# Moving the read-back DMAs of the transposed hidden blocks (`read_hidT`) from the SP queue to the ACT queue

A Trainium2 kernel in raw Bass, reviewed for correctness before it was run.

## The reference

~~~python
import numpy as np
import jax
import jax.numpy as jnp
def _softmax(x, axis=-1):
    return jax.nn.softmax(x, axis=axis)
def _gelu(x):
    return jax.nn.gelu(x, approximate=True)
def _silu(x):
    return jax.nn.silu(x)
def _sigmoid(x):
    return jax.nn.sigmoid(x)
def _layernorm(x, axis=-1, eps=1e-05):
    m = jnp.mean(x, axis=axis, keepdims=True)
    v = jnp.var(x, axis=axis, keepdims=True)
    return (x - m) / jnp.sqrt(v + eps)
def _scatter_add(tgt, idx, src, axis=0):
    return tgt.at[idx].add(src)
def _segment_sum(src, seg, n):
    return jax.ops.segment_sum(src, seg, n)
kernel_name = 'mk_cond_resid_d4_seqx_r4_b1aca9'
def setup_inputs(seed: int=0):
    np.random.seed(seed)
    _w = jnp.asarray
    def _rec_inputs():
        import jax
        import jax.numpy as jnp
        _rk = jax.random.key(seed)
        x = 7.22e-05 + 1 * jax.random.normal(jax.random.fold_in(_rk, 1), (64, 64, 256), jnp.float32)
        _lenS = 64 - jax.random.randint(jax.random.fold_in(_rk, 7), (64,), 0, max(1, 64 // 4) + 1, jnp.int32)
        _lenS2 = 64 - jax.random.randint(jax.random.fold_in(_rk, 8), (64,), 0, max(1, 64 // 4) + 1, jnp.int32)
        cond_8 = -0.104238 + 1.01173 * jax.random.normal(jax.random.fold_in(_rk, 11), (64, 8), jnp.float32)
        return (x, cond_8)
    x, cond_8 = _rec_inputs()
    def _L0_cond_setup():
        import jax, jax.numpy as jnp
        import numpy as np
        TOP_K = 2
        NUM_MOE_LAYERS = 12
        def _gemma_mlp(x, gate_w, up_w, down_w):
            g = jnp.einsum('bsh,hi->bsi', x, gate_w)
            u = jnp.einsum('bsh,hi->bsi', x, up_w)
            return jnp.einsum('bsi,ih->bsh', jax.nn.gelu(g, approximate=True) * u, down_w)
        key = jax.random.key(seed)
        ks = jax.random.split(key, 8)
        B, S, H, I, E = (32, 64, 256, 1024, 8)
        std = 0.02
        return {'x': jax.random.normal(ks[0], (B, S, H), jnp.float32), 'router_logits': jax.random.normal(ks[1], (B, E), jnp.float32), 'skill_gate': jax.random.normal(ks[2], (E, H, I), jnp.float32) * std, 'skill_up': jax.random.normal(ks[3], (E, H, I), jnp.float32) * std, 'skill_down': jax.random.normal(ks[4], (E, I, H), jnp.float32) * std, 'shared_gate': jax.random.normal(ks[5], (H, I), jnp.float32) * std, 'shared_up': jax.random.normal(ks[6], (H, I), jnp.float32) * std, 'shared_down': jax.random.normal(ks[7], (I, H), jnp.float32) * std}
    _L0_cond_all = _L0_cond_setup()
    _L0_cond_in = {k: v for k, v in _L0_cond_all.items() if k in ('skill_gate', 'skill_up', 'skill_down', 'shared_gate', 'shared_up', 'shared_down')}
    del _L0_cond_all
    def _L1_cond_setup():
        import jax, jax.numpy as jnp
        import numpy as np
        key = jax.random.key(seed)
        k1, k2, k3, k4, k5 = jax.random.split(key, 5)
        B, N, T, O, G = (32, 64, 256, 256, 8)
        x = jax.random.normal(k1, (B, N, T), dtype=jnp.float32)
        y = jax.random.uniform(k2, (B, G), dtype=jnp.float32)
        weight = jax.random.normal(k3, (G, O, T), dtype=jnp.float32) * (1.0 / np.sqrt(T))
        mask = jax.random.uniform(k4, (O, T), dtype=jnp.float32)
        bias = jax.random.normal(k5, (O,), dtype=jnp.float32)
        return {'x': x, 'y': y, 'weight': weight, 'mask': mask, 'bias': bias}
    _L1_cond_all = _L1_cond_setup()
    _L1_cond_in = {k: v for k, v in _L1_cond_all.items() if k in ('weight', 'mask', 'bias')}
    del _L1_cond_all
    def _L2_cond_setup():
        import jax, jax.numpy as jnp
        import numpy as np
        R = 16
        ALPHA = 32.0
        SCALING = ALPHA / R
        key = jax.random.key(seed)
        ks = jax.random.split(key, 6)
        B, T, C, O, E = (16, 375, 256, 256, 8)
        x = jax.random.normal(ks[0], (B, T, C), dtype=jnp.float32)
        w = jax.random.uniform(ks[1], (B, E), dtype=jnp.float32)
        W_base = jax.random.normal(ks[2], (O, C), dtype=jnp.float32) * 0.02
        b_base = jax.random.normal(ks[3], (O,), dtype=jnp.float32) * 0.02
        As = jax.random.normal(ks[4], (E, R, C), dtype=jnp.float32) * 0.02
        Bs = jax.random.normal(ks[5], (E, O, R), dtype=jnp.float32) * 0.02
        return {'x': x, 'w': w, 'W_base': W_base, 'b_base': b_base, 'As': As, 'Bs': Bs}
    _L2_cond_all = _L2_cond_setup()
    _L2_cond_in = {k: v for k, v in _L2_cond_all.items() if k in ('W_base', 'b_base', 'As', 'Bs')}
    del _L2_cond_all
    def _L3_cond_setup():
        import jax, jax.numpy as jnp
        import numpy as np
        B, S, D = (16, 512, 256)
        E, H = (8, 512)
        key = jax.random.key(seed)
        ks = jax.random.split(key, 8)
        scale = 0.02
        x = jax.random.normal(ks[0], (B, S, D), dtype=jnp.float32)
        opcode_onehot = jax.random.uniform(ks[1], (B, E), dtype=jnp.float32)
        W_up = jax.random.normal(ks[2], (E, H, D), dtype=jnp.float32) * scale
        b_up = jnp.zeros((E, H), dtype=jnp.float32)
        W_gate = jax.random.normal(ks[3], (E, H, D), dtype=jnp.float32) * scale
        b_gate = jnp.zeros((E, H), dtype=jnp.float32)
        W_down = jax.random.normal(ks[4], (E, D, H), dtype=jnp.float32) * scale
        b_down = jnp.zeros((E, D), dtype=jnp.float32)
        return {'x': x, 'opcode_onehot': opcode_onehot, 'W_up': W_up, 'b_up': b_up, 'W_gate': W_gate, 'b_gate': b_gate, 'W_down': W_down, 'b_down': b_down}
    _L3_cond_all = _L3_cond_setup()
    _L3_cond_in = {k: v for k, v in _L3_cond_all.items() if k in ('W_up', 'b_up', 'W_gate', 'b_gate', 'W_down', 'b_down')}
    del _L3_cond_all
    return {'x': x, 'cond_8': cond_8, 'L0_cond_skill_gate': _L0_cond_in['skill_gate'], 'L0_cond_skill_up': _L0_cond_in['skill_up'], 'L0_cond_skill_down': _L0_cond_in['skill_down'], 'L0_cond_shared_gate': _L0_cond_in['shared_gate'], 'L0_cond_shared_up': _L0_cond_in['shared_up'], 'L0_cond_shared_down': _L0_cond_in['shared_down'], 'L1_cond_weight': _L1_cond_in['weight'], 'L1_cond_mask': _L1_cond_in['mask'], 'L1_cond_bias': _L1_cond_in['bias'], 'L2_cond_W_base': _L2_cond_in['W_base'], 'L2_cond_b_base': _L2_cond_in['b_base'], 'L2_cond_As': _L2_cond_in['As'], 'L2_cond_Bs': _L2_cond_in['Bs'], 'L3_cond_W_up': _L3_cond_in['W_up'], 'L3_cond_b_up': _L3_cond_in['b_up'], 'L3_cond_W_gate': _L3_cond_in['W_gate'], 'L3_cond_b_gate': _L3_cond_in['b_gate'], 'L3_cond_W_down': _L3_cond_in['W_down'], 'L3_cond_b_down': _L3_cond_in['b_down']}
def reference(x, cond_8, L0_cond_skill_gate, L0_cond_skill_up, L0_cond_skill_down, L0_cond_shared_gate, L0_cond_shared_up, L0_cond_shared_down, L1_cond_weight, L1_cond_mask, L1_cond_bias, L2_cond_W_base, L2_cond_b_base, L2_cond_As, L2_cond_Bs, L3_cond_W_up, L3_cond_b_up, L3_cond_W_gate, L3_cond_b_gate, L3_cond_W_down, L3_cond_b_down):
    import jax
    import jax.numpy as jnp
    def _L0_cond_ref(x, router_logits, skill_gate, skill_up, skill_down, shared_gate, shared_up, shared_down):
        import jax, jax.numpy as jnp
        import numpy as np
        TOP_K = 2
        NUM_MOE_LAYERS = 12
        def _gemma_mlp(x, gate_w, up_w, down_w):
            g = jnp.einsum('bsh,hi->bsi', x, gate_w)
            u = jnp.einsum('bsh,hi->bsi', x, up_w)
            return jnp.einsum('bsi,ih->bsh', jax.nn.gelu(g, approximate=True) * u, down_w)
        B = x.shape[0]
        E = skill_gate.shape[0]
        rw = jax.nn.softmax(router_logits.astype(jnp.float32), axis=-1)
        w, sel = jax.lax.top_k(rw, TOP_K)
        w = w / w.sum(axis=-1, keepdims=True)
        w = w.astype(x.dtype)
        scale = 1.0 / NUM_MOE_LAYERS
        w = scale * w + (1.0 - scale) * jax.lax.stop_gradient(w)
        dense_w = jnp.zeros((B, E), x.dtype).at[jnp.arange(B)[:, None], sel].add(w)
        def step(acc, params):
            g, u, d, we = params
            return (acc + we[:, None, None] * _gemma_mlp(x, g, u, d), None)
        out, _ = jax.lax.scan(step, jnp.zeros_like(x), (skill_gate, skill_up, skill_down, dense_w.T))
        out = out + _gemma_mlp(x, shared_gate, shared_up, shared_down)
        return out
    def _L1_cond_ref(x, y, weight, mask, bias):
        import jax, jax.numpy as jnp
        import numpy as np
        masked_w = weight * mask[None, :, :]
        w_bot = jnp.einsum('bg,got->bot', y, masked_w)
        return jnp.einsum('bnt,bot->bno', x, w_bot) + bias
    def _L2_cond_ref(x, w, W_base, b_base, As, Bs):
        import jax, jax.numpy as jnp
        import numpy as np
        R = 16
        ALPHA = 32.0
        SCALING = ALPHA / R
        out = jnp.einsum('btc,oc->bto', x, W_base) + b_base
        h = jnp.einsum('btc,erc->bter', x, As)
        lora = jnp.einsum('bter,eor,be->bto', h, Bs, w)
        return out + lora * SCALING
    def _L3_cond_ref(x, opcode_onehot, W_up, b_up, W_gate, b_gate, W_down, b_down):
        import jax, jax.numpy as jnp
        import numpy as np
        B, S, D = (16, 512, 256)
        E, H = (8, 512)
        expert = jnp.argmax(opcode_onehot, axis=-1)
        wu, bu = (W_up[expert], b_up[expert])
        wg, bg = (W_gate[expert], b_gate[expert])
        wd, bd = (W_down[expert], b_down[expert])
        up = jnp.einsum('bsd,bhd->bsh', x, wu) + bu[:, None, :]
        gate = jnp.einsum('bsd,bhd->bsh', x, wg) + bg[:, None, :]
        hidden = jax.nn.silu(up) * gate
        out = jnp.einsum('bsh,bdh->bsd', hidden, wd) + bd[:, None, :]
        return out
    x = x + _L0_cond_ref(x, cond_8, L0_cond_skill_gate, L0_cond_skill_up, L0_cond_skill_down, L0_cond_shared_gate, L0_cond_shared_up, L0_cond_shared_down)
    x = x + _L1_cond_ref(x, cond_8, L1_cond_weight, L1_cond_mask, L1_cond_bias)
    x = x + _L2_cond_ref(x, cond_8, L2_cond_W_base, L2_cond_b_base, L2_cond_As, L2_cond_Bs)
    x = x + _L3_cond_ref(x, cond_8, L3_cond_W_up, L3_cond_b_up, L3_cond_W_gate, L3_cond_b_gate, L3_cond_W_down, L3_cond_b_down)
    return x
_drawn_inputs = setup_inputs
def setup_inputs(seed=0):
    import zlib
    import numpy as np
    out = dict(_drawn_inputs(seed))
    spreads = {'L3_cond_b_up': (0.0, 0.8), 'L3_cond_b_gate': (0.0, 0.8), 'L3_cond_b_down': (0.0, 0.1)}
    factors = {'L2_cond_b_base': 7.118}
    for name, (base, spread) in spreads.items():
        noise = np.random.default_rng([zlib.crc32(name.encode()), seed]).standard_normal(out[name].shape)
        drawn = base * np.exp(spread * noise) if base else spread * noise
        out[name] = jnp.asarray(drawn.astype(out[name].dtype))
    for name, factor in factors.items():
        out[name] = (out[name] * factor).astype(out[name].dtype)
    return out
~~~

## The kernel before

This version passed the check below.

Parts that the change does not touch are left out, as marked.

~~~python
from collections import namedtuple
from contextlib import ExitStack
import concourse.bass as bass
from concourse import mybir
F32 = mybir.dt.float32
F32R = mybir.dt.float32r
I32 = mybir.dt.int32
ALU = mybir.AluOpType
ACT = mybir.ActivationFunctionType
AX = mybir.AxisListType
P = 128
NB, S, D = 64, 64, 256
E = 8
DC = D // P
I0, I3 = 1024, 512
R, ALPHA = 16, 32.0
NSH = NB // 2
NMIXED0 = E // 2
FULL0 = NB - NMIXED0
NR0 = FULL0 + 2 * NMIXED0
FIRST = 4
EARLY = 16
LATE = NSH - EARLY
UE, UL = EARLY // 2, LATE // 2
NU = NSH // 2
S0, S1 = EARLY, EARLY + NR0
WPIECES = 16
WFIRST = 6
NSTAGE = 4
# ... lines 30 to 33 left out
SLOTS = SLOTS0 + SLOTS3
PIECE = 1024
NRAW = 3
# ... lines 37 to 40 left out
MAT = PIECE
SPARE = MAT + 4 * PIECE
NBIAS = 2 * I3 + D
E_GAP, BIAS_GAP = 5, 7
BSLOTS = NBIAS // D
NRESULT = 4
NGATHER = G3 // NMIXED3
MIXED = NGATHER - 1
BODY = NR0 // NMIXED0 - 1
HALVES = (4, 12)
TOP_SCALE = 1.0 / 12
WARM_UP = 12
DMA_RING = 6144
Place = namedtuple("Place", "full half mixed stored")
def place_at(m, k):
# ... lines 56 to 58 left out
    return Place(2 + (BODY - 2) * m + k - past, HALVES.index(k) if k in HALVES else None, m, stored)
def place(s):
    return place_at((s - 2) // BODY, (s - 2) % BODY)
FIRST_TWO = place(0), place(1)
LAST_TWO = place(NR0 - 2), place(NR0 - 1)
def build(nc, x, xT, cond, condT, w0, w1, mask, b1, w2, b2, w3, b3, out):
    mixes = nc.dram_tensor("mixes", (WPIECES, P, NU * P), F32, kind="Internal").ap()
    x3 = nc.dram_tensor("x3", (NB, S, D), F32, kind="Internal").ap()
    chosen_rows = nc.dram_tensor("chosen_rows", (NB, P, D), F32, kind="Internal").ap()
    squares = nc.dram_tensor("squares", (2, 2, P, I0 // 2), F32, kind="Internal").ap()
    with ExitStack() as ctx:
        def sb(name, shape, dt=F32):
            return ctx.enter_context(nc.sbuf_tensor(name, shape, dt))
        def sem(name):
            return ctx.enter_context(nc.semaphore(name))
        acc = sb("acc", [P, NB, D])
        W = sb("W", [P, 2, 2 * EXP0], F32R)
        Wh, Wl = W[:, 0, :], W[:, 1, :]
        raw = sb("raw", [P, NRAW, PIECE])
        RS = sb("RS", [P, 4096], F32R)
        FS = sb("FS", [P, 2560])
# ... lines 80 to 99 left out
        XSET = [RS[:, at:at + 1024] for at in (0, 3072)]
# ... lines 101 to 130 left out
        square = [X1[:, :], acc[:, NSH + 25:NSH + 27, :].rearrange("p a d -> p (a d)")]
        hidT = [hid, [routing[:, I0 // 2 * h:I0 // 2 * (h + 1)] for h in range(2)]]
        chosen_out = [acc[:, NSH + 29 + r, :] for r in range(2)]
        chosen_in = [[acc[:, 56 + 4 * b + 2 * w:58 + 4 * b + 2 * w, :] for w in range(2)] for b in range(2)]
# ... lines 135 to 150 left out
        bank = [ctx.enter_context(nc.psum_tensor(f"bank{k}", [P, 512], F32)) for k in range(8)]
# ... lines 152 to 190 left out
        squared = sem("squared")
        square_out = [sem(f"square_out{h}") for h in range(2)]
        hidT_in = [[sem(f"hidT_in{p}{h}") for h in range(2)] for p in range(2)]
        down_done, acc_done, add_step = sem("down_done"), sem("acc_done"), sem("add_step")
        join_step, late_step, x1_done, t1_done = sem("join_step"), sem("late_step"), sem("x1_done"), sem("t1_done")
# ... lines 196 to 229 left out
        def turned_hid(p, h):
            return hidT[p][h].rearrange("p (a k t) -> p k a t", a=4, k=4)
        def turned_mixed(p, h, c):
            return hidT[p][h].rearrange("p (a x) -> p a x", a=4)[:, :, 32 * c:32 * (c + 1)]
        block = ctx.enter_context(nc.Block())
        @block.sync
        def _(sp):
# ... lines 237 to 278 left out
                load_x(g, g % 2)
                home_x(g - 2)
            def load_skill(g, p, at):
                slot = 2 * at.full if at.half is None else 2 * FULL0 + 2 * at.mixed
                batches = table_values(sp, source[0:1, bass.ds(slot, 2)], NB - 1)
                sp.wait_ge(xl_done, g - 1)
                load_x(g, p, batches)
            def store_chosen(g, r, at):
                sp.wait_ge(acc_done, g + 1)
                f = at.full if at.half is None else FULL0 + at.mixed
                sp.dma_start(chosen_rows[bass.ds(f, 1)].rearrange("a p d -> (a p) d"), chosen_out[r])\
                    .then_inc(stored[r], 16)
            def load_mixed0(m, half, pieces, free):
                experts = table_values(sp, chosen_mixed0[0:1, bass.ds(2 * m, 2)], E)
                sp.wait_ge(acc_done, free)
                for k in pieces:
                    i, e = k // 2, experts[k % 2]
                    sp.dma_start(mixed0_w[k], w0[bass.ds(e, 1), :, (3 * half + i) * PIECE:(3 * half + i + 1) * PIECE]
                                 .rearrange("a p n -> p (a n)")).then_inc(mixed0_in[i], 16)
            def load_chosen(n, u, buffer, after=None, last=()):
                slots = [s for i in range(4)
                         for s in table_values(sp, slots_of[0:1, bass.ds(8 * u + 2 * i, 2)], SLOTS0 - 1)]
                if after is not None:
                    sp.wait_ge(x1_done, after)
                for r, at in enumerate(last):
                    sp.wait_ge(stored[r], 16 * at.stored)
                for i in range(4):
                    for w in range(2):
                        sp.dma_start(chosen_in[buffer][w][S * (i % 2):S * (i % 2) + S, i // 2, :],
                                     chosen_rows.rearrange("f (j s) d -> (f j) s d", j=2)[bass.ds(slots[2 * i + w], 1)]
                                     .rearrange("a s d -> (a s) d")).then_inc(chosen_rows_in[buffer], 16)
            for g in range(4, WFIRST + 4):
                load_shared(g)
            for n in range(0, WPIECES - 4, 4):
                g = WFIRST + n // 2 + 4
                spill(n)
                spill(n + 1)
                load_shared(g)
                spill(n + 2)
                load_shared(g + 1)
                spill(n + 3)
            spill(WPIECES - 4)
            spill(WPIECES - 3)
            sp.wait_ge(tables_ready, 1)
            load_skill(S0, 0, FIRST_TWO[0])
            spill(WPIECES - 2)
            load_skill(S0 + 1, 1, FIRST_TWO[1])
            for pair in range(EARLY - 2, NU):
                home_x(pair)
            spill(WPIECES - 1)
            def read_hidT(s, p, h, at):
                n = P if at.half is None else S
                sp.wait_ge(square_out[h], 16 * s + 16)
                sp.dma_start(hidT[p][h].rearrange("p (a x) -> p a x", a=4)[:, :, 0:n],
                             squares[p, h].rearrange("(a i) (g x) -> (i g) a x", a=4, g=4)[:, :, 0:n])\
                    .then_inc(hidT_in[p][h], 16)
            for k in range(NSTAGE):
                sp.wait_ge(spilled[k], 16 * WPIECES // NSTAGE)
            load_skill(S0 + 2, 0, place_at(0, 0))
            read_hidT(0, 0, 0, FIRST_TWO[0])
            load_skill(S0 + 3, 1, place_at(0, 1))
            read_hidT(0, 0, 1, FIRST_TWO[0])
            read_hidT(1, 1, 0, FIRST_TWO[1])
            with sp.Fori(0, NMIXED0) as m:
                for k in range(BODY):
                    s, p = 2 + BODY * m + k, k % 2
                    at, before = place_at(m, k), place_at(m, k - 1)
                    load_skill(S0 + s + 2, p, place_at(m, k + 2))
                    read_hidT(s - 1, 1 - p, 1, before)
                    if k < HALVES[0] + 1:
                        load_mixed0(m, 0, ((0, 1), (2,), (3,), (4,), (5,))[k], S0 + BODY * m)
                    elif HALVES[0] + 3 <= k < HALVES[0] + 8:
                        load_mixed0(m, 1, ((0, 1), (2,), (3,), (4,), (5,))[k - HALVES[0] - 3],
                                    S0 + BODY * m + HALVES[0] + 3)
                    read_hidT(s, p, 0, at)
                    if place_at(m, k - 2).half != 0:
                        store_chosen(S0 + s - 2, p, place_at(m, k - 2))
            def load_late(t, ks=(0, 1)):
                for k in ks:
                    sp.wait_ge(xl_done, S1 + 2 * t + k - 1)
                    load_x(EARLY + 2 * t + k, k)
            def store_x3(n, u):
                sp.wait_ge(x3_done, 2 * n + 2)
                sp.dma_start(x3.rearrange("(u t j) s d -> u (j s) t d", t=2, j=2)[bass.ds(u, 1)]
                             .rearrange("a p t d -> p (a t) d"),
                             x3out.rearrange("p (t d) -> p t d", t=2)).then_inc(x3_stored, 16)
            load_late(0, (0,))
            read_hidT(NR0 - 3, 1, 1, place(NR0 - 3))
            read_hidT(NR0 - 2, 0, 0, LAST_TWO[0])
            load_late(0, (1,))
            store_chosen(S1 - 4, 0, place(NR0 - 4))
            read_hidT(NR0 - 2, 0, 1, LAST_TWO[0])
            read_hidT(NR0 - 1, 1, 0, LAST_TWO[1])
            read_hidT(NR0 - 1, 1, 1, LAST_TWO[1])
            store_chosen(S1 - 3, 1, place(NR0 - 3))
            load_late(1)
            load_chosen(0, 0, 0, last=LAST_TWO)
            store_chosen(S1 - 2, 0, LAST_TWO[0])
            for dst, src in ((b12, b1), (b2s, b2)):
                sp.dma_start(dst, src.rearrange("(a d) -> a d", a=1).broadcast_to([P, D])).then_inc(biases_in, 16)
            for c in range(DC):
                sp.dma_start(b1c[:, c:c + 1], b1[P * c:P * (c + 1)].rearrange("(p a) -> p a", a=1))\
                    .then_inc(biases_in, 16)
            sp.wait_ge(down_done, 2 * S1)
            load_mix(0, 0)
            store_chosen(S1 - 1, 1, LAST_TWO[1])
            for r in range(2):
                sp.wait_ge(stored[r], 16 * LAST_TWO[r].stored + 16)
            load_chosen(1, 1, 1)
            load_mix(1, 1)
            load_late(2)
            load_chosen(2, UE, 0, after=1)
            load_mix(UE, 0, after=2)
            load_chosen(3, 2, 1, after=2)
            store_x3(0, 0)
            load_mix(2, 1, after=4)
            load_chosen(4, UE + 1, 0, after=3)
            store_x3(1, 1)
            load_mix(UE + 1, 0, after=6)
            with sp.Fori(2, UL - 1) as k:
                load_late(k + 1)
                load_chosen(2 * k + 1, k + 1, 1, after=2 * k)
                store_x3(2 * k - 2, UE - 2 + k)
                load_mix(k + 1, 1, after=4 * k)
                load_chosen(2 * k + 2, UE + k, 0, after=2 * k + 1)
                store_x3(2 * k - 1, k)
                load_mix(UE + k, 0, after=4 * k + 2)
            def load_bias3():
                for e in range(E):
                    sp.dma_start(acc[:, bias_rows(e):bias_rows(e) + BSLOTS, :].rearrange("p a d -> p (a d)"),
                                 b3[e:e + 1].broadcast_to([P, NBIAS])).then_inc(bias3_in, 16)
            load_chosen(NU - 1, NU - 1, 1, after=NU - 2)
            store_x3(2 * UL - 4, UE + UL - 3)
            load_mix(NU - 1, 1, after=4 * UL - 4)
            sp.wait_ge(x1_done, NU - 2)
            load_bias3()
            store_x3(2 * UL - 3, UL - 1)
            store_x3(2 * UL - 2, UE + UL - 2)
            def gather(r, q, after=None):
                batches = table_values(sp, source[0:1, bass.ds(SLOTS0 + first_slot(r, q), 2)], NB - 1)
                if after is not None:
                    sp.wait_ge(x3_stored, 16 * after)
                for j, b in enumerate(batches):
                    sp.dma_start(gathered[q][S * j:S * (j + 1), :], x3[bass.ds(b, 1)].rearrange("a s d -> (a s) d"))\
# ... lines 423 to 465 left out
        def _(pool):
# ... lines 467 to 530 left out
            def w0_piece(e, i):
                return w0[bass.ds(e, 1), :, i * PIECE:(i + 1) * PIECE].rearrange("a p n -> p (a n)")
            before = [64, 64, 128]
            def expert(turn, slot, this, after=None, end=None, stacks=False):
                if end is not None:
                    pool.wait_ge(add_step, end)
                for i in range(6):
                    k = i % NRAW
                    if stacks and i == 4:
                        for b in range(2):
                            pool.wait_ge(mixed_in[b], 2 * WPIECES)
                    pool.wait_ge(raw_in[k], before[k] + 32 * turn + 16 * (i // NRAW) + 16)
                    split(k, slot * EXP0 + i * PIECE, split_step, 12 * turn + 2 * i)
                    if i < NRAW:
# ... lines 545 to 563 left out
            expert(E, 1, 0, end=pool.value_load(end0[0:1, E - 2:E - 1], min_val=1, max_val=FULL0))
            at_raw = [before[k] + 32 * (E + 1) for k in range(NRAW)]
            load(2, w2)
            pool.wait_ge(down_done, 2 * S1)
# ... lines 568 to 598 left out
        def _(pe):
# ... lines 600 to 627 left out
            SHARED, SHARED_LATE = -1, E
# ... lines 629 to 780 left out
            def down_chosen(s, h, e):
                if place(s).half is None:
                    down(S0 + s, s % 2, h, e, 2 * (S0 + s) + h)
                else:
                    down_mixed(S0 + s, s % 2, place(s), h)
            def load_expert_at(s):
                return load_expert(place(s)) if place(s).half is None else None
            def chosen_group(s):
                g, p, at, before = S0 + s, s % 2, place(s), None
                e = load_expert_at(s)
                for h in range(2):
# ... lines 792 to 795 left out
                if s > 1:
                    before = load_expert_at(s - 2)
                for h in range(2):
                    if s == 0:
                        down_shared(g - 2, 2 + h)
                    elif s > 1:
                        down_chosen(s - 2, h, before)
            def group(g, p, n=3, e=None, before=None, xset=1):
                up_gate(g, p, 0, e, 2 * g, first=n < 1, xset=xset)
                if n > 0:
                    turn(1, 2 * g - 1, first=n < 2)
                    down(g - 1, 1 - p, 0, before, 2 * g - 2, first=n < 3)
                up_gate(g, p, 1, e, 2 * g + 1, first=n < 1, xset=xset)
                if n == 2:
                    pe.wait_ge(route_read, 1)
                turn(0, 2 * g, first=n < 1)
                if n > 0:
                    down(g - 1, 1 - p, 1, before, 2 * g - 1, first=n < 3)
            pe.wait_ge(consts_made, 2)
            with pe.Fori(0, WARM_UP):
                pe.matmul(out_ps[1][:, 0:P], ident[:, :], ident[:, :], start=True, stop=True)
            group(0, 0, n=0, e=SHARED, xset=0)
            group(1, 1, n=1, e=SHARED, before=SHARED, xset=0)
            route_counts_()
            group(2, 0, n=2, e=SHARED, before=SHARED, xset=0)
            group(3, 1, e=SHARED, before=SHARED, xset=0)
            route_sums_()
            pair_shared(FIRST, 1, first=True)
# ... lines 824 to 828 left out
            pe.wait_ge(tables_ready, 1)
            for s in range(NR0):
                chosen_group(s)
            def token(k):
# ... lines 833 to 900 left out
            up_gate_late(0, 0, 0)
            last = load_expert_at(NR0 - 2)
            for h in range(2):
                down_chosen(NR0 - 2, h, last)
            up_gate_late(0, 0, 1)
            last = load_expert_at(NR0 - 1)
            down_chosen(NR0 - 1, 0, last)
            up_gate_late(0, 0, 2)
            down_chosen(NR0 - 1, 1, last)
            down_late(0, 0, first=True)
            turn_x1(0, first=True)
# ... lines 912 to 1008 left out
            def down3(r, q, e):
# ... lines 1010 to 1027 left out
                mm.then_inc(down3_done, 1)
            def step3(r, q, before=True, after=True, after2=True, first=False, e_before=None):
                i = NGATHER * r + q
                if before:
                    down3(*step_at(r - 1, q - 1 + NGATHER), e_before)
                if after:
# ... lines 1034 to 1040 left out
                return e_before
            turn_x3(0, 0, first=True)
            lora(NU - 1)
            up_gate3(0, 0, load_expert3(0, 0))
            pe.wait_ge(x3_done, 2 * NU)
            prime(out3_ps[1][:, 0:D]).then_inc(primed, 1)
            turn_x3(1, 1)
            e = step3(0, 0, before=False, first=True)
            for q in range(1, 4):
                e = step3(0, q, e_before=e)
            down3(0, 3, e)
            with pe.Fori(0, NMIXED3 - 1) as ring:
                for k in range(NGATHER):
                    r, q = step_at(ring, 4 + k)
                    e = step3(r, q, before=k > 0, e_before=e)
                down3(ring + 1, 3, e)
            for q in range(4, NGATHER):
                e = step3(NMIXED3 - 1, q, before=q > 4, after=q < NGATHER - 1, after2=q < NGATHER - 2, e_before=e)
            down3(NMIXED3 - 1, MIXED, e)
        @block.scalar
        def _(act):
            act.wait_ge(route_max, 1)
            act.activation(small[:, 32:40], condt, ACT.Exp, bias=small[:, 17:18],
                           accum_out=small[:, 18:19]).then_inc(route_exp, 1)
            act.activation(small[:, 323:324], condt[:, 0:1], ACT.Gelu_apprx_tanh)
            def split_x(g, p, free=None, xset=1, mixed=False):
                act.wait_ge(xraw_in[p], 16 * (g - p) + 32)
                if free is not None:
                    act.wait_ge(up_done, free)
                if mixed:
                    act.activation(xm[:, 0:P].rearrange("p (j s) -> p j s", j=2), raw_by_depth(p)[:, 0], ACT.Copy).then_inc(xh_done, 1)
                    return
                act.activation(by_depth(xh[xset][p]), raw_by_depth(p), ACT.Copy).then_inc(xh_done, 1)
            def gelu(h, n2, first=False, n=512, squares=None):
                act.wait_ge(gate_done, n2 + 1)
                if squares is not None:
                    act.wait_ge(squared, squares)
                elif not first:
                    act.wait_ge(hid_done, n2 - 1)
                act.activation(gl[h][:, 0:n], gate_ps[h][:, 0:n], ACT.Gelu_apprx_tanh).then_inc(gelu_done, 1)
            def hidden_hi(h, n2, first=False):
                act.wait_ge(turn_done, n2 + 1)
                if not first:
                    act.wait_ge(down_done, n2 - 1)
                act.activation(hh[h], turn_ps[h][:, :], ACT.Copy).then_inc(hh_done, 1)
            def write_square(s, p, h, at):
                n = P if at.half is None else S
                act.wait_ge(squared, 2 * s + h + 1)
                act.dma_start(squares[p, h].rearrange("p (g x) -> p g x", g=4)[:, :, 0:n],
                             square[h][:, 0:4 * n].rearrange("p (g x) -> p g x", g=4)).then_inc(square_out[h], 16)
            def hidden_hi_chosen(s, p, h, at):
                act.wait_ge(hidT_in[p][h], 8 * (s - p) + 16)
                act.wait_ge(down_done, 2 * (S0 + s) + h - 1)
                if at.half is None:
                    act.activation(by_chunk(turn_ps[h][:, :]), turned_hid(p, h), ACT.Copy)
                    act.activation(by_chunk(hh[h]), turned_hid(p, h), ACT.Copy).then_inc(hh_done, 1)
                else:
                    act.activation(hm[h][:, 0:P].rearrange("p (a t) -> p a t", a=4), turned_mixed(p, h, 0), ACT.Copy)\
                        .then_inc(hh_done, 1)
            def hidden_hi_shared(h, n2):
                act.wait_ge(hid_done, n2 + 1)
                act.wait_ge(down_done, n2 - 1)
                act.activation(hh[h], hid[h], ACT.Copy).then_inc(hh_done, 1)
            def stack(n):
                k, here = n // 2 % 2, half_rows(n)
                act.wait_ge(masked, n // 2 + 1)
                if n >= 4:
                    act.wait_ge(mixed_in[1], 2 * (n - 4) + 2)
                act.activation(stacked[n % 4][here, :], raw[here, k, :], ACT.Copy).then_inc(stack_hi, 1)
            def mix_out(s):
                n, half = s // 2, s % 2
                act.wait_ge(mixed_in[0], s + 1)
                if half == 0 and n >= NSTAGE:
                    act.wait_ge(spilled[n % NSTAGE], 16 * (n // NSTAGE))
                dst = staged[n % NSTAGE].rearrange("p (b q r) -> p q b r", q=8, r=4)[:, 4 * half:4 * half + 2]
                act.activation(dst, mix_ps[0].rearrange("p (q b r) -> p q b r", q=2, r=4), ACT.Copy)\
                    .then_inc(mixed_out[0], 1)
            def pair_shared(g, xset, first=False, last=False, mixes_from=None):
                def mix(i):
                    if mixes_from is not None:
                        mix_out(mixes_from + i)
                        if i % 2 == 1 and (mixes_from + i) // 2 + 4 < WPIECES:
                            stack((mixes_from + i) // 2 + 4)
                    elif first and i % 2 == 1:
                        stack(i // 2)
                gelu(0, 2 * g)
                mix(0)
                if first:
                    hidden_hi(1, 2 * g - 1)
                else:
                    hidden_hi_shared(1, 2 * g - 1)
                mix(1)
                for p in range(1 if last else 2):
                    split_x(g + 2 + p, p, free=2 * g, xset=1 - xset)
                for q in range(1, 4):
                    gelu(q % 2, 2 * g + q)
                    mix(2 * q)
                    hidden_hi_shared((q - 1) % 2, 2 * g + q - 1)
                    mix(2 * q + 1)
            def chosen_group(s, p, at, before_at, after_at):
                g, n = S0 + s, 512 if at.half is None else D
                gelu(0, 2 * g, n=n, squares=None if isinstance(s, int) and s == 0 else 2 * s - 1)
                if before_at is None:
                    hidden_hi_shared(1, 2 * g - 1)
                if after_at is None:
                    for k in range(2):
                        split_x(g + 1 + k, k, xset=0)
                else:
                    split_x(g + 1, 1 - p, free=2 * g, mixed=after_at.half is not None)
                write_square(s, p, 0, at)
                gelu(1, 2 * g + 1, n=n, squares=None if isinstance(s, int) and s == 0 else 2 * s)
                if before_at is not None:
                    hidden_hi_chosen(s - 1, 1 - p, 0, before_at)
                write_square(s, p, 1, at)
                if before_at is not None:
                    hidden_hi_chosen(s - 1, 1 - p, 1, before_at)
            def group(g, p, n=3, after=1, xset=1):
                gelu(0, 2 * g, first=n < 1)
                if n > 0:
                    hidden_hi(1, 2 * g - 1, first=n < 2)
                if after == 1:
                    split_x(g + 1, 1 - p, free=None if n < 1 else 2 * g, xset=xset)
                elif after == 2:
                    for k in range(2):
                        split_x(g + 1 + k, k, xset=xset)
                gelu(1, 2 * g + 1, first=n < 1)
                hidden_hi(0, 2 * g, first=n < 1)
            def first_piece(i):
                act.wait_ge(first_in[i], 16)
                act.activation(Wh[:, i * PIECE:(i + 1) * PIECE], first_raw[i], ACT.Copy).then_inc(first_hi, 1)
            first_piece(0)
            split_x(0, 0, xset=0)
            for i in (1, 3, 4):
                first_piece(i)
            gelu(0, 0, first=True)
            first_piece(2)
            split_x(1, 1, xset=0)
            first_piece(5)
            gelu(1, 1, first=True)
            hidden_hi(0, 0, first=True)
            group(1, 1, n=1, xset=0)
            group(2, 0, xset=0)
            group(3, 1, after=2)
            pair_shared(FIRST, 1, first=True)
            for i, g in enumerate(range(WFIRST, EARLY - 2, 2)):
                pair_shared(g, i % 2, mixes_from=8 * i)
            pair_shared(EARLY - 2, 0, last=True)
            chosen_group(0, 0, FIRST_TWO[0], None, FIRST_TWO[1])
            chosen_group(1, 1, FIRST_TWO[1], FIRST_TWO[0], place(2))
            with act.Fori(0, NMIXED0) as m:
                for k in range(BODY):
                    chosen_group(2 + BODY * m + k, k % 2, place_at(m, k), place_at(m, k - 1), place_at(m, k + 1))
            chosen_group(NR0 - 2, 0, LAST_TWO[0], place(NR0 - 3), LAST_TWO[1])
            chosen_group(NR0 - 1, 1, LAST_TWO[1], LAST_TWO[0], None)
            def hi(arrived, count, dst, src, done, free=None, freed=None):
                act.wait_ge(arrived, count)
                if free is not None:
                    act.wait_ge(free, freed)
                act.activation(dst, src, ACT.Copy).then_inc(done, 1)
            def gelu_late(k, q, squares=None):
                gelu(q % 2, 2 * (S1 + 2 * k) + q, squares=squares)
            def hidden_hi_late(k, q):
                hidden_hi_shared(q % 2, 2 * (S1 + 2 * k) + q)
            def split_unit(k, xset):
                for p in range(2):
                    split_x(S1 + 2 * k + p, p, free=2 * (S1 + 2 * k - 2), xset=xset)
            halves = (slice(0, S), slice(S, P))
            def x1_out(n):
                act.wait_ge(t1_done, n + 1)
                act.activation(X1[:, :], side_ps[:, :], ACT.Copy).then_inc(x1t_done, 1)
            def x2_hi(n):
                act.wait_ge(t2_done, n + 1)
                for c in range(DC):
                    op = act.activation(x2h[:, 2 * P * c:2 * P * (c + 1)], turn2_ps[:, 2 * P * c:2 * P * (c + 1)],
                                        ACT.Identity, bias=b1c[:, c:c + 1])
                op.then_inc(x2h_done, 1)
            def ranks_hi(n):
                for pair in range(2):
                    act.wait_ge(turnr_done, 2 * n + pair + 1)
                    act.activation(rsplit[0][:, P * pair:P * (pair + 1)], low_ps[pair][:, 3 * P:4 * P], ACT.Copy)\
                        .then_inc(rh_done, 1)
            gelu_late(0, 0, squares=2 * NR0 - 1)
            hidden_hi_chosen(NR0 - 1, 1, 0, LAST_TWO[1])
            gelu_late(0, 1, squares=2 * NR0)
            hidden_hi_chosen(NR0 - 1, 1, 1, LAST_TWO[1])
            hidden_hi_late(0, 0)
            gelu_late(0, 2)
            hidden_hi_late(0, 1)
            x1_out(0)
            split_unit(1, 1)
            gelu_late(0, 3)
            hidden_hi_late(0, 2)
            act.wait_ge(biases_in, 64)
            x2_hi(0)
            hidden_hi_late(0, 3)
            gelu_late(1, 0)
            def unit(k, xset, last=False):
                n = 2 * k - 1
                ranks_hi(n - 1)
                x1_out(n)
                hidden_hi_late(k, 0)
                gelu_late(k, 1)
                hidden_hi_late(k, 1)
                x2_hi(n)
                if not last:
                    split_unit(k + 1, 1 - xset)
                gelu_late(k, 2)
                ranks_hi(n)
                x1_out(n + 1)
                hidden_hi_late(k, 2)
                gelu_late(k, 3)
                hidden_hi_late(k, 3)
                x2_hi(n + 1)
                if not last:
                    gelu_late(k + 1, 0)
            unit(1, 1)
            with act.Fori(1, UL // 2 - 1) as two:
                unit(2 * two, 0)
                unit(2 * two + 1, 1)
            unit(UL - 2, 0)
            unit(UL - 1, 1, last=True)
            x1_out(NU - 1)
            ranks_hi(NU - 2)
            def bias_starts(r, q):
                slot = first_slot(r, q)
                return table_values(act, bias_at[0:1, bass.ds(slot, 2 if q == MIXED else 1)], bias_rows(E - 1))
            def bias_in_psum(starts, ps, part, slots, done):
                for j, at in enumerate(starts):
                    rows_ = slice(0, P) if len(starts) == 1 else halves[j]
                    op = act.activation(ps[rows_, 0:slots * D],
                                        acc[rows_, bass.ds(at + part, slots), :].rearrange("p a d -> p (a d)"), ACT.Copy)
                op.then_inc(done, 1)
            def up_bias(i, p, starts, first=False):
# ... lines 1274 to 1299 left out
            def x3_hi(r, q, first=False):
# ... lines 1301 to 1306 left out
                else:
                    act.activation(x3h, turn3_ps[:, 0:D], ACT.Copy).then_inc(x3h_done, 1)
            def step3(r, q, before=True, after=True, after2=True, first=False, second=False):
                i, p = NGATHER * r + q, q % 2
                if before:
                    hidden3_hi(*step_at(r - 1, q - 1 + NGATHER), second=second)
                silu(i, p, first=first)
# ... lines 1314 to 1329 left out
            x3_hi(0, 0, first=True)
            step3(0, 0, before=False, first=True)
            act.wait_ge(primed, 2)
            step3(0, 1, second=True)
# ... lines 1334 to 1342 left out
        def _(dve):
# ... lines 1344 to 1348 left out
            TT, TS, STT = dve.tensor_tensor, dve.tensor_scalar, dve.scalar_tensor_tensor
# ... lines 1350 to 1534 left out
            def hidden_squares(s, h, at):
                n = 512 if at.half is None else D
                dve.wait_ge(hid_done, 2 * (S0 + s) + h + 1)
                if not (isinstance(s, int) and s == 0):
                    dve.wait_ge(square_out[h], 16 * s)
                dve.transpose(square[h][:, 0:n], gl[h][:, 0:n]).then_inc(squared, 1)
            def hidden_lo_chosen(s, p, h, at):
# ... lines 1542 to 1591 left out
            def add(g, p, at):
# ... lines 1593 to 1604 left out
                STT(chosen_out[p], out_ps[p][:, 0:D], weight, scaled if at.half is None else held, ALU.mult, ALU.add)\
                    .then_inc(acc_done, 1)
            def chosen_group(s, p, at, before_at, after_at, add_at=None):
                g = S0 + s
                hidden_chosen(s, 0, at)
                if before_at is None:
                    hidden_lo_shared(1, 2 * g - 1)
                hidden_squares(s, 0, at)
# ... lines 1613 to 1618 left out
                hidden_squares(s, 1, at)
                if before_at is None:
                    add_pair(g - 2)
                    return
                hidden_lo_chosen(s - 1, 1 - p, 0, before_at)
                if add_at is not None:
                    add(g - 2, p, add_at)
                hidden_lo_chosen(s - 1, 1 - p, 1, before_at)
            def group(g, p, n=3, after=1, xset=1, between=None):
                for h in range(2):
# ... lines 1629 to 1675 left out
            for k in range(NSTAGE):
                dve.wait_ge(spilled[k], 16 * WPIECES // NSTAGE)
            chosen_group(0, 0, FIRST_TWO[0], None, FIRST_TWO[1])
            chosen_group(1, 1, FIRST_TWO[1], FIRST_TWO[0], place(2))
            with dve.Fori(0, NMIXED0) as m:
                for k in range(BODY):
                    chosen_group(2 + BODY * m + k, k % 2, place_at(m, k), place_at(m, k - 1), place_at(m, k + 1),
                                 place_at(m, k - 2))
            chosen_group(NR0 - 2, 0, LAST_TWO[0], place(NR0 - 3), LAST_TWO[1], place(NR0 - 4))
            chosen_group(NR0 - 1, 1, LAST_TWO[1], LAST_TWO[0], None, place(NR0 - 3))
            dve.wait_ge(x_in_acc, 32 * NU)
            def hidden_late(k, q, lows=None):
# ... lines 1688 to 1745 left out
            hidden_late(0, 0, lows=2 * S1 - 2)
            hidden_lo_chosen(NR0 - 1, 1, 0, LAST_TWO[1])
            add(S1 - 2, 0, LAST_TWO[0])
            hidden_late(0, 1, lows=2 * S1 - 2)
            hidden_lo_chosen(NR0 - 1, 1, 1, LAST_TWO[1])
            hidden_lo_late(0, 0)
            add(S1 - 1, 1, LAST_TWO[1])
            join(0, 0, 0)
            hidden_late(0, 2)
# ... lines 1755 to 1767 left out
            hidden_late(1, 0)
            def unit(k, xset, before, last=False, second=False):
                n = 2 * k - 1
                weigh(n - 1, before)
                ranks_lo(n - 1)
                hidden_lo_late(k, 0)
# ... lines 1774 to 1831 left out
            def hidden3_lo(r, q):
# ... lines 1833 to 1835 left out
                else:
                    TT(h3l, turnh_ps[:, :], h3h.bitcast(F32), ALU.subtract).then_inc(h3l_done, 1)
            def step3(r, q, before=True, after=True, first=False, early=False):
                i = NGATHER * r + q
                if before:
                    hidden3_lo(*step_at(r - 1, q - 1 + NGATHER))
                hidden3(i, q % 2, first=first)
                if after:
                    x3_lo(*step_at(r, q + 1))
                if before:
                    finish3(i - 1, (q - 1) % NGATHER, first=early)
            x3_lo(0, 0)
            finish(NU - 1)
            step3(0, 0, before=False, first=True)
            for i in range(1, NGATHER + 4):
                step3(i // NGATHER, i % NGATHER, early=i <= NRESULT)
# ... lines 1852 to 1858 left out
def kernel(x, cond_8, L0_cond_skill_gate, L0_cond_skill_up, L0_cond_skill_down, L0_cond_shared_gate,
# ... lines 1860 to 1900 left out
    aps = {k: nc.dram_tensor(f"in_{k}", v.shape, mybir.dt.from_np(v.dtype), kind="ExternalInput").ap()
           for k, v in ins.items()}
    out = nc.dram_tensor("out_rows", (NB, S, D), F32, kind="ExternalOutput").ap()
# ... lines 1904 to 1907 left out
~~~

## The change

In the chosen-expert groups each hidden half is transposed in blocks by the Vector engine, written to the DRAM scratch `squares` by a DMA from ACT, and read back rearranged into `hidT`. The change issues that read-back from ACT too, next to `write_square` and ahead of the activations that consume it. SP then no longer stands in a `square_out` wait between its loads of x, its mixed-weight loads and its stores, so it can run ahead. Semaphores, counts, shapes and buffers stay as they were.

~~~diff
--- before.py
+++ after.py
@@ -325,33 +325,22 @@
             load_skill(S0 + 1, 1, FIRST_TWO[1])
             for pair in range(EARLY - 2, NU):
                 home_x(pair)
             spill(WPIECES - 1)
-            def read_hidT(s, p, h, at):
-                n = P if at.half is None else S
-                sp.wait_ge(square_out[h], 16 * s + 16)
-                sp.dma_start(hidT[p][h].rearrange("p (a x) -> p a x", a=4)[:, :, 0:n],
-                             squares[p, h].rearrange("(a i) (g x) -> (i g) a x", a=4, g=4)[:, :, 0:n])\
-                    .then_inc(hidT_in[p][h], 16)
             for k in range(NSTAGE):
                 sp.wait_ge(spilled[k], 16 * WPIECES // NSTAGE)
             load_skill(S0 + 2, 0, place_at(0, 0))
-            read_hidT(0, 0, 0, FIRST_TWO[0])
             load_skill(S0 + 3, 1, place_at(0, 1))
-            read_hidT(0, 0, 1, FIRST_TWO[0])
-            read_hidT(1, 1, 0, FIRST_TWO[1])
             with sp.Fori(0, NMIXED0) as m:
                 for k in range(BODY):
                     s, p = 2 + BODY * m + k, k % 2
                     at, before = place_at(m, k), place_at(m, k - 1)
                     load_skill(S0 + s + 2, p, place_at(m, k + 2))
-                    read_hidT(s - 1, 1 - p, 1, before)
                     if k < HALVES[0] + 1:
                         load_mixed0(m, 0, ((0, 1), (2,), (3,), (4,), (5,))[k], S0 + BODY * m)
                     elif HALVES[0] + 3 <= k < HALVES[0] + 8:
                         load_mixed0(m, 1, ((0, 1), (2,), (3,), (4,), (5,))[k - HALVES[0] - 3],
                                     S0 + BODY * m + HALVES[0] + 3)
-                    read_hidT(s, p, 0, at)
                     if place_at(m, k - 2).half != 0:
                         store_chosen(S0 + s - 2, p, place_at(m, k - 2))
             def load_late(t, ks=(0, 1)):
                 for k in ks:
@@ -362,15 +351,10 @@
                 sp.dma_start(x3.rearrange("(u t j) s d -> u (j s) t d", t=2, j=2)[bass.ds(u, 1)]
                              .rearrange("a p t d -> p (a t) d"),
                              x3out.rearrange("p (t d) -> p t d", t=2)).then_inc(x3_stored, 16)
             load_late(0, (0,))
-            read_hidT(NR0 - 3, 1, 1, place(NR0 - 3))
-            read_hidT(NR0 - 2, 0, 0, LAST_TWO[0])
             load_late(0, (1,))
             store_chosen(S1 - 4, 0, place(NR0 - 4))
-            read_hidT(NR0 - 2, 0, 1, LAST_TWO[0])
-            read_hidT(NR0 - 1, 1, 0, LAST_TWO[1])
-            read_hidT(NR0 - 1, 1, 1, LAST_TWO[1])
             store_chosen(S1 - 3, 1, place(NR0 - 3))
             load_late(1)
             load_chosen(0, 0, 0, last=LAST_TWO)
             store_chosen(S1 - 2, 0, LAST_TWO[0])
@@ -1087,8 +1071,14 @@
                 n = P if at.half is None else S
                 act.wait_ge(squared, 2 * s + h + 1)
                 act.dma_start(squares[p, h].rearrange("p (g x) -> p g x", g=4)[:, :, 0:n],
                              square[h][:, 0:4 * n].rearrange("p (g x) -> p g x", g=4)).then_inc(square_out[h], 16)
+            def read_hidT(s, p, h, at):
+                n = P if at.half is None else S
+                act.wait_ge(square_out[h], 16 * s + 16)
+                act.dma_start(hidT[p][h].rearrange("p (a x) -> p a x", a=4)[:, :, 0:n],
+                             squares[p, h].rearrange("(a i) (g x) -> (i g) a x", a=4, g=4)[:, :, 0:n])\
+                    .then_inc(hidT_in[p][h], 16)
             def hidden_hi_chosen(s, p, h, at):
                 act.wait_ge(hidT_in[p][h], 8 * (s - p) + 16)
                 act.wait_ge(down_done, 2 * (S0 + s) + h - 1)
                 if at.half is None:
@@ -1149,10 +1139,12 @@
                     split_x(g + 1, 1 - p, free=2 * g, mixed=after_at.half is not None)
                 write_square(s, p, 0, at)
                 gelu(1, 2 * g + 1, n=n, squares=None if isinstance(s, int) and s == 0 else 2 * s)
                 if before_at is not None:
+                    read_hidT(s - 1, 1 - p, 1, before_at)
                     hidden_hi_chosen(s - 1, 1 - p, 0, before_at)
                 write_square(s, p, 1, at)
+                read_hidT(s, p, 0, at)
                 if before_at is not None:
                     hidden_hi_chosen(s - 1, 1 - p, 1, before_at)
             def group(g, p, n=3, after=1, xset=1):
                 gelu(0, 2 * g, first=n < 1)
@@ -1219,8 +1211,9 @@
                     act.wait_ge(turnr_done, 2 * n + pair + 1)
                     act.activation(rsplit[0][:, P * pair:P * (pair + 1)], low_ps[pair][:, 3 * P:4 * P], ACT.Copy)\
                         .then_inc(rh_done, 1)
             gelu_late(0, 0, squares=2 * NR0 - 1)
+            read_hidT(NR0 - 1, 1, 1, LAST_TWO[1])
             hidden_hi_chosen(NR0 - 1, 1, 0, LAST_TWO[1])
             gelu_late(0, 1, squares=2 * NR0)
             hidden_hi_chosen(NR0 - 1, 1, 1, LAST_TWO[1])
             hidden_hi_late(0, 0)
~~~

## The check

The check is the build for the chip, then a run in the instruction-level simulator with its race detector on. The run must end, and the outputs must be finite and agree with the reference within bounds. The ways it can end:

A. it passes
B. a data race: two accesses to the same memory (SBUF, PSUM or DRAM) that nothing orders, a PSUM bank conflict among them
C. a semaphore race: a wait that different increments can meet, or an increment or clear that is not ordered with a wait and can change what the wait sees
D. deadlock or hang: instructions wait on each other for ever, whether the build finds the cycle, the simulator stops, or the run times out
E. NaN or inf turns up in an output or on the way
F. wrong values: finite, but they differ from the reference by more than the check allows
G. a read of memory that was never written or still holds another tile's data, or an access out of bounds
H. the build refuses the kernel: no space, an operand or instruction that the hardware rules do not allow, or a check of the builder such as low-precision accumulation
I. the chip stops the program with an error

## The review, before the run

**Counts.** `read_hidT(s, p, 0)` runs in every `chosen_group(s)`, which is 68 times with NR0 = 68. `read_hidT(s - 1, 1 - p, 1)` runs for s = 1..67, and the call after `gelu_late(0, 0, ...)` adds s = 67. Each `hidT_in[p][h]` gets 34 increments of 16. The wait `8 * (s - p) + 16` matches trip by trip, also in the loop, since BODY = 16 keeps the parity.

**Deadlock on ACT.** In group s the h = 1 read waits for `square_out[1]` at 16s, whose write was issued in group s-1. The h = 0 read waits for 16s+16, whose write was issued earlier in the same group. Each `hidden_hi_chosen` follows the read that it waits for. The Vector engine needs nothing that ACT does later. Safe.

**`squares` in DRAM.** Read after write: the full `square_out` count is waited for. Write s+2 over read s: ACT passes the `hidT_in` wait for s in group s+1. Safe.

**Semaphore sharing.** `hidden_squares` waits for `square_out[h]` at 16s before transpose s, so two writes never share that semaphore in flight. Safe.

**`hidT` reuse.** Read s+2 waits for `square_out`, hence for `squared` of s+2, which follows `hidden_lo_chosen(s, ...)` on the Vector engine. The ACT reads of s precede the `gelu` that feeds that same chain. At the start, the Vector engine's earlier uses of `hid` and `routing` come before `squared` of group 0, and ACT inherits that through `squared`. Safe.

**What SP loses.** The removed calls were also SP's only waits on `square_out`, so everything later on SP needs another guard.
- `load_skill` and `load_late` have `xl_done`.
- `load_mixed0` has `acc_done`, and SP keeps its `spilled` waits.
- `store_chosen` has `acc_done`.
- `load_mix(0, 0)` has `down_done`.
- `load_chosen(1, 1, 1)` has explicit `stored` waits.

`load_chosen(0, 0, 0, last=LAST_TWO)` is different. Its target `chosen_in[0]` is acc rows 56..59. `square[1]` is `acc[:, NSH + 25:NSH + 27, :]`, which is rows 57 and 58 with NSH = 32. The last read of those rows is the DMA `write_square(67, 1, 1, ...)`. LAST_TWO[1] is a full group, so it reads all 512 columns, and it is finished only when `square_out[1]` reaches 16·68 = 1088.

Before the change, SP waited for exactly 1088 in `read_hidT(NR0 - 1, 1, 1, ...)` ahead of this load. The remaining SP waits are these:
- `store_chosen(S1 - 3, ...)` needs `acc_done` >= S1-2. That add runs in the Vector engine's last chosen group, after `hidden_squares(67, 1)`. It proves that the transpose wrote `square[1]`, not that the DMA has read it.
- `load_late(1)` needs `xl_done` up to S1+2. On ACT the matching splits come before `write_square(s, p, 0, at)`, and the Vector engine's lows presumably sit at the matching place, in the omitted lines between its two `hidden_squares`.
- `stored[r] >= 16 * at.stored` covers earlier stores from `chosen_out`, rows 61 and 62.

None of them descends from the completion of that write. The only remaining waiter for 1088 is ACT, after `gelu_late(0, 0)`, and no signal goes from there to SP before the load. The two DMAs sit on different queues. The Trainium skill's page "DMA: Bandwidth & Descriptors" says only the full completion count shows that a transfer is done, and nothing orders DMAs across engines. In time the write probably finishes first, since the store takes its own DMA latency, so values may come out right. The order is still missing.

`square[0]` is `X1`. ACT itself waits for `square_out[0]` at 1088 before `x1_out(0)`. Safe.

**Shapes and numerics.** The access patterns are unchanged and the arithmetic is untouched.

**Least trust:** `load_chosen(0, 0, 0, last=LAST_TWO)` against the last `write_square` from `square[1]`.

A 17%, B 72%, C 3%, D 3%, E 0.5%, F 2%, G 1%, H 1%, I 0.5%

Forecast: B.

## The result

The version failed with a data race.

~~~text
RaceCondition: Single-core race (core 0)
WRITE(acc) without proper synchronization with prior op READ(acc) that updates square_out1 to 1088, but this WRITE only waited on square_out1 >= 1072. Both are SDMA packets (numbered per (queue, engine) ring, over the whole run, in the order their producers registered them): prior is packets on HWDGE queue of Activation (qActDynamicHW) engines 0,1,2,3,4,5,6,7,8,9,10,11,12,13,14,15 (#269 on engine 0); current is packets on HWDGE queue of SP (qSPDynamicHW) engines 0,1,2,3,4,5,6,7,8,9,10,11,12,13,14,15 (#352 on engine 0): different DMA queues, and nothing but a waited semaphore orders packets acr [cut]
Prior Instruction I-24893 : ACT DMACopy wait:S[squared]>=136 out=[dt.float32@squares_set+196608:[[512, 128], [1, 512]]] in=[dt.float32@acc_set+14592:[[16384, 128], [1, 512]]] queue=qActDynamicHW mode=Copy oob_is_err=True cce_op=AluOpType.bypass single_packet=False ant_dge_precooked=True  update:S[square_out1]+=16
Current Instruction I-988 :  SP DMACopy out=[dt.float32@acc_set+14848:[[16384, 64], [1, 256]], R64[SP_bcreg0_lo:SP_bcreg0_hi]] in=[dt.float32@chosen_rows_set:R[SP_tmp_986][[256, 64], [1, 256]], R64[SP_bcreg0_lo:SP_bcreg0_hi]] queue=qSPDynamicHW mode=Copy oob_is_err=True cce_op=AluOpType.bypass single_packet=False ant_dge_precooked=False  update:S[chosen_rows_in0]+=16
~~~

## The repair

A later version passed the same check. Against the failing version:

~~~diff
--- before.py
+++ after.py
@@ -296,18 +296,19 @@
                     sp.dma_start(mixed0_w[k], w0[bass.ds(e, 1), :, (3 * half + i) * PIECE:(3 * half + i + 1) * PIECE]
                                  .rearrange("a p n -> p (a n)")).then_inc(mixed0_in[i], 16)
             def load_chosen(n, u, buffer, after=None, last=()):
                 slots = [s for i in range(4)
                          for s in table_values(sp, slots_of[0:1, bass.ds(8 * u + 2 * i, 2)], SLOTS0 - 1)]
                 if after is not None:
                     sp.wait_ge(x1_done, after)
                 for r, at in enumerate(last):
                     sp.wait_ge(stored[r], 16 * at.stored)
+                    sp.wait_ge(square_out[r], 16 * NR0)
                 for i in range(4):
                     for w in range(2):
                         sp.dma_start(chosen_in[buffer][w][S * (i % 2):S * (i % 2) + S, i // 2, :],
                                      chosen_rows.rearrange("f (j s) d -> (f j) s d", j=2)[bass.ds(slots[2 * i + w], 1)]
                                      .rearrange("a s d -> (a s) d")).then_inc(chosen_rows_in[buffer], 16)
             for g in range(4, WFIRST + 4):
                 load_shared(g)
             for n in range(0, WPIECES - 4, 4):
                 g = WFIRST + n // 2 + 4
~~~

## Why

The fault is an ordering that was lost when a line was removed. The SP stream used to run `read_hidT(NR0 - 1, 1, 1, LAST_TWO[1])` before `load_chosen(0, 0, 0, last=LAST_TWO)`. Inside it stood `sp.wait_ge(square_out[h], 16 * s + 16)`, which for s = NR0 - 1 = 67 is 16·67 + 16 = 1088. That wait served the read-back, and it also kept SP from reaching the load before the last write to `squares` was done. The change moved the call to ACT, and the wait went with it.

Two sets of rows in `acc` overlap. `square[1]` is `acc[:, NSH + 25:NSH + 27, :]`, which is rows 57 and 58 with NSH = 32. `chosen_in[0]` covers rows 56 to 59.

The tool's offsets agree, since a row is 256 elements. The prior read starts at 14592 = 57·256 and takes 512 elements, so rows 57 and 58. It goes to `squares` at 196608 = 3·128·512, which is `squares[1, 1]`, and it waits for `squared` at 136 = 2·67 + 1 + 1. That is `write_square(67, 1, 1, ...)`, a full group. The current write starts at 14848 = 58·256, covers 64 partitions and updates `chosen_rows_in0`. That is the copy with i = 0, w = 1 of a load into buffer 0.

The load is the first one, `load_chosen(0, 0, 0, last=LAST_TWO)`. Later loads of buffer 0 wait on `x1_done`. On ACT the `hidden_hi_chosen(NR0 - 1, 1, ...)` calls, whose `hh_done` the Vector engine awaits before its first `join`, stand behind the moved read, which waits for 1088.

The message says that SP had only `square_out1 >= 1072`, and 1072 = 16·67. That fits two waits that SP may inherit. One is `dve.wait_ge(square_out[h], 16 * s)` in `hidden_squares` for s = 67. It stands before the add whose `acc_done` is awaited by `store_chosen(S1 - 3, 1, place(NR0 - 3))`. The other is ACT's read-back of s = 66. Both precede completion of the last write, which is the increment from 1072 to 1088. No later wait on SP before the load adds that increment: the `stored` counts speak only of stores from `chosen_out`.

The repair puts `sp.wait_ge(square_out[r], 16 * NR0)` into the loop over `last` in `load_chosen`. With NR0 = 68 it waits for 1088, and only the first `load_chosen` call passes `last`. The wait for r = 1 is the cure: the DMA that reads rows 57 and 58 must have completed before SP issues the overwrite. This is a real order, the one SP had before the change, and not a silenced check. It adds no cycle, because ACT issues that write inside its last `chosen_group`, which needs nothing from this load.

The wait for r = 0 concerns `square[0]`, which is `X1`. The load does not touch it, and ACT already waits for `square_out[0]` at 1088 before `x1_out(0)`. It looks unnecessary for this report; a version with only the r = 1 wait was not run. The moved ACT reads were left as they are.

The evidence does not settle which inherited wait gave the 1072. Nor does it show whether the values would have been wrong, since the race ended the run.

## On a chip

Nothing on the chip orders the ACT write-out of rows 57 and 58 against the SP load into the same rows: the Trainium skill's page "DMA: Bandwidth & Descriptors" says that nothing orders DMAs across engines and that only the full completion count shows the data has landed. If the load overtook the read, `squares[1, 1]` would take chosen rows in place of the transposed hidden block, and the last chosen group would be silently wrong. By the code the write-out is probably earlier, since SP first waits for an add and for a store, so harm may be rare; no chip run is shown.

## The review in hindsight

The forecast was right in letter, in the instruction pair and in the count of 1088; it did not name the 1072. The step that decided it was to treat the removed calls as waits and not only as copies: "The removed calls were also SP's only waits on `square_out`, so everything later on SP needs another guard." The review then went down the SP stream, found a guard for the other accesses it listed, and set the `load_chosen` target rows 56..59 beside the `square[1]` rows 57 and 58.

It also kept apart two facts that are easily confused. Of `acc_done` it said that it "proves that the transpose wrote `square[1]`, not that the DMA has read it". The tool's 1072 against 1088 is exactly that gap. No real flaw shows in the reasoning; the placement of the Vector engine's lows was inferred from omitted lines and marked as presumed.

## What to carry to other kernels

When a DMA moves from one engine's queue to another, its wait moves too. List every later instruction on the old engine and name, for each whose access conflicts with work that the removed wait proved complete, another wait that still orders it after that event. For a buffer that a DMA reads out, a semaphore showing that the buffer was filled, or that a later compute step ran, is no release by itself: an overwrite by a compute engine or by a DMA on another queue must stand behind something that proves the DMA's read complete, as a wait, its own or an inherited one, for the full completion count of the DMA that reads does. Check aliases by row numbers, since buffers with different names can be slices of one tensor.
